# A change to a kernel

A Trainium2 kernel in raw Bass. Each change is traced through the code before it is run; then its result is given, and at the end why.

## The inputs

From the reference program:

~~~python
kernel_name = 'mk_adj_resnorm_d4_adj_r2_c87d3d'
~~~

The reference program's inputs, by name, type and shape:

~~~text
x: float32 [128, 64, 384]
adj: float32 [128, 64, 64]
L0_gnn_Wq: float32 [384, 384]
L0_gnn_Wk: float32 [384, 384]
L0_gnn_Wv: float32 [384, 384]
L0_gnn_bv: float32 [384]
L0_gnn_Wo: float32 [384, 384]
L0_gnn_bo: float32 [384]
L1_gnn_Wq: float32 [384, 384]
L1_gnn_bq: float32 [384]
L1_gnn_Wk: float32 [384, 384]
L1_gnn_bk: float32 [384]
L1_gnn_Wv: float32 [384, 384]
L1_gnn_bv: float32 [384]
L1_gnn_beta: float32 []
L2_gnn_Wl: float32 [2, 384, 384]
L2_gnn_bl: float32 [2, 384]
L2_gnn_Ws: float32 [2, 384, 384]
L2_gnn_bs: float32 [2, 384]
L2_gnn_Wr: float32 [2, 384, 384]
L2_gnn_br: float32 [2, 384]
L2_gnn_ln_w: float32 [2, 384]
L2_gnn_ln_b: float32 [2, 384]
L3_gnn_Wq: float32 [384, 384]
L3_gnn_Wk: float32 [384, 384]
L3_gnn_Wv: float32 [384, 384]
L3_gnn_bv: float32 [384]
L3_gnn_Wo: float32 [384, 384]
L3_gnn_bo: float32 [384]
~~~

## The kernel

This version passes the check below. Parts that the changes do not touch are left out, as marked.

~~~python
from contextlib import ExitStack
import concourse.bass as bass
from concourse import mybir
F32 = mybir.dt.float32
F32R = mybir.dt.float32r
ALU = mybir.AluOpType
ACT = mybir.ActivationFunctionType
AX = mybir.AxisListType
P = 128
NODES = 64
D = 384
KT = D // P
HEADS = 12
PAIRS = HEADS // 2
GPU = P // NODES
UNITS = 4
# ... lines 17 to 22 left out
def counted(value):
    return not isinstance(value, int) or value > 0
def inside(index, count):
    return not isinstance(index, int) or 0 <= index < count
def over_groups(eng, groups, group, peeled=1):
# ... lines 28 to 36 left out
def spread(src):
    return src.rearrange("(i k c) (a f) -> i a c k f", k=4 * UNITS, c=32, a=4)
def blocks(raw):
    return raw[:, :, :].rearrange("p t n -> p (t n)").rearrange("p (k f) -> p k f", f=D // 4)
class Shared:
    def __init__(self, nc, ctx, first_mat, first_rows):
        def sb(name, shape, dt=F32):
            return ctx.enter_context(nc.sbuf_tensor(name, shape, dt))
        self.ones = sb("ones", [P, P])
        self.ident = sb("ident", [P, P])
        self.mhalf = sb("mhalf", [P, 1])
        self.minus = sb("minus", [P, 1])
        self.epst = sb("epst", [P, 1])
        self.epsi = sb("epsi", [P, 1])
        self.v2 = [sb(f"v2{b}", [P, UNITS * GPU, PAIRS, 64]) for b in range(2)]
        self.even_odd = sb("even_odd", [P, 2])
        self.raw = [sb(f"raw{m}", [P, KT, D]) for m in range(4)]
        self.W = [sb(f"w{m}", [P, 2, KT, D], F32R) for m in range(4)]
        self.xa = [sb(f"xa{b}", [P, 4 * UNITS, D // 4]) for b in range(2)]
        self.xF = [sb(f"xF{b}", [P, KT, ROWS]) for b in range(2)]
        self.yo = [sb(f"yo{b}", [P, D]) for b in range(2)]
        self.s_out = [nc.alloc_semaphore(f"s_out{b}") for b in range(2)]
        self.xT = [sb(f"xT{b}", [P, 2, KT, ROWS], F32R) for b in range(2)]
        self.s_xa = [nc.alloc_semaphore(f"s_xa{b}") for b in range(2)]
        self.dve_turn, self.act_x, self.low_x, self.dve_wt, self.act_w, self.dve_w = (
            nc.alloc_semaphore(x) for x in ("dve_turn", "act_x", "low_x", "dve_wt", "act_w", "dve_w"))
        self.s_raw = [nc.alloc_semaphore(f"s_raw{m}") for m in range(4)]
# ... lines 64 to 92 left out
    def load_matrix(self, queue, m, mat, turned, parts=range(4)):
# ... lines 94 to 97 left out
        for a in parts:
            q = slice(32 * a, 32 * a + 32)
            if turned:
                part = mat.rearrange("(k c) (a f) -> a c k f", c=32, a=4)[a]
                queue.dma_start(blocks(self.raw[m])[q, :, :], part).then_inc(self.s_raw[m], 16)
            else:
                part = mat.rearrange("(a t r) n -> a r t n", a=4, r=32)[a]
                queue.dma_start(self.raw[m][q, :, :], part).then_inc(self.s_raw[m], 16)
            self.loads[m] += 16
    def load(self, sp, mats, turned, free=None):
        for m, mat in enumerate(mats):
            if free:
# ... lines 110 to 120 stand in the diff
            return ctx.enter_context(nc.sbuf_tensor(f"{tag}_{name}", shape, F32))
        self.qT = [sb(f"qT{b}", [P, KT, ROWS]) for b in range(count)]
        self.k2 = [sb(f"k2{b}", [P, KT, 2, ROWS]) for b in range(count)]
# ... lines 124 to 129 stand in the diff
    def sb(self, name, shape, dt=F32):
        return self.ctx.enter_context(self.nc.sbuf_tensor(f"{self.tag}_{name}", shape, dt))
    def ps(self, name, shape):
        return self.ctx.enter_context(self.nc.psum_tensor(f"{self.tag}_{name}", shape, F32))
    def sem(self, name):
        self.sems.append(self.nc.alloc_semaphore(f"{self.tag}_{name}"))
        return self.sems[-1]
def attention_pass(nc, tag, src, dst, adj, me, keys, scale, wo, bv, bo, beta, edge_factor, groups, shared, nxt):
    units = groups * UNITS
    adj_g = adj.rearrange("(i u p) k -> i p u k", u=UNITS, p=P)
    src_u = src.rearrange("(i u p) d -> i u p d", u=UNITS, p=P)
    dst_u = dst.rearrange("(i u p) d -> i u p d", u=UNITS, p=P)
    with ExitStack() as ctx:
        a = Pass(nc, ctx, tag)
        W = me.W
        rb, wb = me.rows_base, me.w_base
        ident, raw, s_raw = shared.ident, shared.raw, shared.s_raw
        mhalf, epst = shared.mhalf, shared.epst
        loaded = [64, 64, 64, 16] if me.k == 0 else list(shared.loads)
# ... lines 149 to 151 left out
        xa, xF, xT, s_xa = shared.xa, shared.xF, shared.xT, shared.s_xa
        dve_turn, act_x, low_x = shared.dve_turn, shared.act_x, shared.low_x
        dve_wt, act_w, dve_w = shared.dve_wt, shared.act_w, shared.dve_w
        wt = [a.sb(f"wt{b}", [P, D]) for b in range(2)] if nxt and nxt.turned else None
        edge = [a.sb(f"edge{b}", [P, UNITS, NODES]) for b in range(2)]
        off = a.sb("off", [P, UNITS, NODES])
        sbias = [a.sb(f"sbias{b}", [P, UNITS, NODES]) for b in range(2)]
        ready = me.keys is not None
        follows = nxt is not None and nxt.keys is not None
        next_biases = nxt.row_biases if follows else None
        own_keys = Keys(nc, ctx, f"{tag}_more", 2 - len(keys.qT), False)
        qT, k2 = keys.qT + own_keys.qT, keys.k2 + own_keys.k2
        v2, even_odd = shared.v2, shared.even_odd
        sc = [a.sb(f"sc{b}", [P, HEADS, NODES]) for b in range(2)]
        pr = [a.sb(f"pr{b}", [P, HEADS, NODES]) for b in range(2)]
# ... lines 167 to 170 left out
        xr = [a.sb(f"xr{b}", [P, D]) for b in range(2)]
        res = [a.sb(f"res{b}", [P, D]) for b in range(2)]
        ln = [a.sb(f"ln{b}", [P, 12]) for b in range(2)]
        yo, s_out = shared.yo, shared.s_out
        out_base = 16 * (units // 2) * me.k
        ps_s = a.ps("ps_s", [P, 2 * 512])
        logits = ps_s[:, 8:8 + HEADS * HEAD_STEP].rearrange("p (h x) -> p h x", x=HEAD_STEP)
        ps_t = a.ps("ps_t", [P, 2 * 512])
        ps_o = a.ps("ps_o", [P, 512])
        ps_y = a.ps("ps_y", [P, 512])
        ps_p = [a.ps(f"ps_p{b}", [P, 512]) for b in range(2)]
        s_small = a.sem("s_small")
        c_zero = a.sem("c_zero")
# ... lines 184 to 190 stand in the diff
        dve_off, dve_bias, dve_kb, dve_sc, dve_mx, dve_mn, dve_sum, dve_inv, dve_o = (
            a.sem(x) for x in ("dve_off", "dve_bias", "dve_kb", "dve_sc", "dve_mx", "dve_mn",
                               "dve_sum", "dve_inv", "dve_o"))
        dve_m0, dve_rinv, dve_res, dve_bn, dve_mv, act_nm, ready_y = (
            a.sem(x) for x in ("dve_m0", "dve_rinv", "dve_res", "dve_bn", "dve_mv", "act_nm", "act_y"))
        pool_sub, pool_p, pool_ve, pool_rs, pool_v, pool_xr, pool_res = (
            a.sem(x) for x in ("pool_sub", "pool_p", "pool_ve", "pool_rs", "pool_v", "pool_xr", "pool_res"))
# ... lines 198 to 206 left out
        BANKS = (0, 1) * 5 if wo else (0, 1, 2, 0, 1, 2, 0, 1, 2, 1)
        def exists(i, pos):
            return inside(i, groups) if AHEAD[pos][0] == "v" else inside(i + 1, groups + (1 if follows else 0))
# ... lines 210 to 215 left out
        def bank_of(pos):
            return (*ps_p, ps_y)[BANKS[pos]]
        def user_before(i, pos):
            bank = BANKS[pos]
            while True:
# ... lines 221 to 223 left out
                if BANKS[pos] == bank:
# ... lines 225 to 227 left out
        def steps_at(i, s, later):
            if not nxt or not isinstance(i, int):
                return ()
            return tuple(j for j in range(steps) if units - 6 + j // 2 + later == i * UNITS + s)
        def has_rows(g):
            return inside(g, groups + (2 if nxt else 0))
        block = ctx.enter_context(nc.Block())
        @block.sync
        def _(sp):
            def rows_in(g, gpar):
                if not has_rows(g):
                    return
                if counted(rb + KT * (g - 1)):
                    sp.wait_ge(dve_turn, rb + KT * (g - 1))
                for j in range(4):
                    part = nxt.src_x[g - groups, j] if isinstance(g, int) and g >= groups else me.src_x[g, j]
                    sp.dma_start(xa[gpar][32 * j:32 * j + 32, :, :], part).then_inc(s_xa[gpar], 16)
            if me.k == 0:
                shared.load_matrix(sp, 1, me.mats[1], True)
                rows_in(1, 1)
                shared.load_matrix(sp, 3, me.mats[3], False)
# ... lines 249 to 255 left out
            for j, b in enumerate(next_biases or ()):
                sp.dma_start(keys.qkb[:, j, :], b.rearrange("(t p) -> p t", p=P),
# ... lines 258 to 261 left out
            if nxt:
                shared.load(sp, nxt.mats, nxt.turned, lambda m: sp.wait_ge(dve_w, wb + KT * min(m + 1, 3)))
            def rows(n, i, s):
                if inside(n, units):
# ... lines 266 to 268 left out
            def store(n, i, s):
                if inside(n, units):
                    sp.wait_ge(ready_y, n + 1)
                    sp.dma_start(dst_u[i, s], yo[s % 2][:, :]).then_inc(s_out[s % 2], 16)
            def group(i, pair, par):
                for s in range(UNITS):
                    n = i * UNITS + s
                    if s == 0 and inside(i + 1, groups):
# ... lines 277 to 293 left out
            if nxt is None:
# ... lines 295 to 297 left out
        def _(pool):
            def rstd(n, b):
                if inside(n, units):
# ... lines 301 to 304 left out
            def value_bias(n, par, s):
                pool.wait_ge(act_v, n + 1)
                got = v2[par][:, GPU * s:GPU * s + GPU, :, :]
                nc.gpsimd.tensor_tensor(got, got, bvs[:, :, :].unsqueeze(1).to_broadcast([P, GPU, PAIRS, 64]),
                                        ALU.add).then_inc(pool_v, 1)
            def output_bias(n, count, b):
                if not inside(n, units) or bo is None:
# ... lines 312 to 314 left out
            def add_rows(n, count, b):
                if not inside(n, units):
# ... lines 317 to 322 left out
            def rows_low(g, gpar, t):
                if not has_rows(g) or isinstance(g, int) and KT * g + t < me.tiles_split:
                    return
                pool.wait_ge(act_x, rb + KT * g + t + 1)
                nc.gpsimd.tensor_tensor(xT[gpar][:, 1, t, :], xF[gpar][:, t, :], xT[gpar][:, 0, t, :].bitcast(F32),
                                        ALU.subtract).then_inc(low_x, 1)
            for g in range(2):
                if me.k == 0 and g == 0:
# ... lines 331 to 333 left out
                if me.k == 0 and g == 1:
                    nc.gpsimd.memset(v2[g][:, :, :, :], 0.0).then_inc(shared.c_v2, 1)
                if me.k == 4 and g == 0:
                    nc.gpsimd.memset(v2[0][:, 6:8, :, :], 0.0).then_inc(shared.c_v2, 1)
            if me.k == 4:
                nc.gpsimd.memset(v2[1][:, :, :, :], 0.0).then_inc(shared.c_v2, 1)
            pool.wait_ge(s_small, 16 * n_small)
            def group(i, pair, par):
                for s in range(UNITS):
# ... lines 343 to 349 left out
                    if counted(2 * (n - 1)):
                        pool.wait_ge(pe_t, 2 * (n - 1))
                    nc.gpsimd.tensor_tensor(pr[b][:, :, :], sc[b][:, :, :],
                                            st[b][:, 0, :].unsqueeze(2).to_broadcast([P, HEADS, NODES]),
# ... lines 354 to 360 left out
                    nc.gpsimd.tensor_tensor(pr[b][:, :, :], pr[b][:, :, :],
                                            st[b][:, 5, :].unsqueeze(2).to_broadcast([P, HEADS, NODES]),
# ... lines 363 to 373 left out
        def _(pe):
            def output_weights():
                pe.wait_ge(s_raw[3], loaded[3])
                for t in range(KT):
                    for o in range(KT):
                        last = nc.tensor.transpose((ps_o, ps_y, ps_t)[t][:, o * P:(o + 1) * P],
                                                   raw[3][:, o, t * P:(t + 1) * P], ident[:, :])
                    last.then_inc(pe_wo, 1)
            def ahead(i, par, pos):
                if not exists(i, pos):
                    return
                bank = bank_of(pos)
                at, (kind, o) = user_before(i, pos)
                if kind == "v":
                    if counted(UNITS * at + o + 1):
                        pe.wait_ge(act_v, UNITS * at + o + 1)
# ... lines 390 to 394 left out
                if kind == "k" and o == 0:
                    pe.wait_ge(act_x, rb + KT * (i + 2))
                    pe.wait_ge(low_x, rb + KT * (i + 2))
                rows = xT[par] if kind == "v" else xT[1 - par]
                if isinstance(i, int) and (i, o) == (0 if kind == "v" else -1, 0):
                    pe.wait_ge(dve_w, wb + KT * ("kqv".index(kind) + 1))
                if isinstance(i, int) and kind != "v" and (i, o) == (groups - 1, 0):
                    pe.wait_ge(dve_w, nxt.w_base + KT * ("kq".index(kind) + 1))
                if kind == "v":
                    for c, (l, r) in enumerate(SPLIT):
                        for t in range(KT):
                            last = nc.tensor.matmul(bank[:, :D], rows[:, l, t, o * P:(o + 1) * P], W[2][:, r, t, :],
                                                    start=c + t == 0, stop=c == 2 and t == KT - 1)
                else:
                    m = "kq".index(kind)
                    for c, (l, r) in enumerate(SPLIT):
                        for t in range(KT):
                            last = nc.tensor.matmul(bank[:, :], W[m][:, l, t, o * P:(o + 1) * P], rows[:, r, t, :],
                                                    start=c + t == 0, stop=c == 2 and t == KT - 1)
                last.then_inc(pe_p, 1)
            def scores_may(n, i, s):
                if not inside(n, units):
# ... lines 417 to 419 left out
            def scores(n, par, s):
                for t in range(KT):
                    for g in range(GPU):
                        for r in range(2):
                            c, q = s * P + g * NODES, slice(64 * r, 64 * r + 64)
                            h = PAIRS * r + 2 * t
                            last = nc.tensor.matmul(logits[g * NODES:(g + 1) * NODES, h:h + 2, :NODES],
                                                    qT[par][q, t, c:c + NODES], k2[par][q, t, :, c:c + NODES],
                                                    start=True, stop=True)
                last.then_inc(pe_s, 1)
            def probs_T(n, b):
                if not inside(n, units):
                    return
                pe.wait_ge(pool_p if wo else act_e, n + 1)
                if wo and isinstance(n, int) and n == 0:
                    pe.wait_ge(dve_wo, KT)
                for h in range(PAIRS):
# ... lines 437 to 439 left out
                    last = nc.tensor.transpose(ps_t[:, h * P:(h + 1) * P], pr[b][:, 2 * h:2 * h + 2, :], ident[:, :])
                    if h in (3, 5):
                        last.then_inc(pe_t, 1)
            def values(n, par, s):
                if not inside(n, units):
# ... lines 445 to 454 left out
                for t in range(KT):
                    for r in range(2):
                        for g in range(GPU):
                            if not wo:
                                h = 2 * t + r
                                last = nc.tensor.matmul(ps_o[g * NODES:(g + 1) * NODES, h * 64:(h + 1) * 64],
                                                        pT[s % 2][:, KT * r + t, g * NODES:(g + 1) * NODES],
                                                        v2[par][:, GPU * s + g, h, :], start=True, stop=True)
                                continue
                            last = nc.tensor.matmul(ps_o[64 * r:64 * r + 64, t * P + g * NODES:t * P + (g + 1) * NODES],
                                                    v2[par][:, GPU * s + g, 2 * t + r, :],
                                                    pT[s % 2][:, KT * r + t, g * NODES:(g + 1) * NODES],
                                                    start=True, stop=True)
                last.then_inc(pe_o, 1)
            def output(n, b):
                if not inside(n, units) or not wo:
# ... lines 471 to 474 left out
                for c, (l, r) in enumerate(((0, 0), (0, 1), (1, 0))):
                    if l:
                        pe.wait_ge(dve_o, n + 1)
                    for t in range(KT):
                        last = nc.tensor.matmul(ps_y[:, :D], oT[b][:, l, t, :], W[3][:, r, t, :],
                                                start=c + t == 0, stop=c == 2 and t == KT - 1)
                last.then_inc(pe_y, 1)
# ... lines 482 to 488 left out
            def group(i, pair, par):
                for s in range(UNITS):
                    n = i * UNITS + s
                    ppar, ps = (par, s - 2) if s >= 2 else (1 - par, s + 2)
                    if s == 0:
                        pe.wait_ge(dve_w, wb + steps)
                        if isinstance(i, int) and i < 2:
# ... lines 496 to 500 left out
                    values(n - 2, ppar, ps)
                    fill(i, par, s, 0)
                    following = (n + 1, i, s + 1) if s < UNITS - 1 else (n + 1, i + 1, 0)
                    if not wo and not BETWEEN[s][2]:
                        scores_may(*following)
                    probs_T(n - 1, 1 - s % 2)
                    fill(i, par, s, 1)
                    if wo or BETWEEN[s][2]:
                        scores_may(*following)
                    output(n - 2, ps % 2)
# ... lines 511 to 516 stand in the diff
            values(units - 1, 1, UNITS - 1)
            output(units - 1, 1)
        @block.scalar
        def _(act):
            def weight_high(feed, step, bank):
                m, t = divmod(step, KT)
                if feed.turned:
                    act.wait_ge(dve_wt, feed.wt_base + step + 1)
                else:
                    act.wait_ge(s_raw[m], (loaded if feed is me else shared.loads)[m])
                got = bank[:, :D] if feed.turned else raw[m][:, t, :]
                nc.scalar.activation(feed.W[m][:, 0, t, :], got, ACT.Copy).then_inc(act_w, 1)
            def output_weight_high(t):
                act.wait_ge(pe_wo, t + 1)
                nc.scalar.activation(W[3][:, 0, t, :], (ps_o, ps_y, ps_t)[t][:, :D], ACT.Copy).then_inc(act_wo, 1)
            def rows_high(g, gpar, t):
                if not has_rows(g) or isinstance(g, int) and KT * g + t < me.tiles_split:
                    return
                act.wait_ge(dve_turn, rb + KT * g + t + 1)
                if counted(g - 1):
                    act.wait_ge(pe_p, turned_by_now(g - 2))
                nc.scalar.activation(xT[gpar][:, 0, t, :], xF[gpar][:, t, :], ACT.Copy).then_inc(act_x, 1)
            def taken(g, gpar, idx, bank):
                act.wait_ge(pe_p, made(g - 1, 4 + idx) if idx < 6 else made(g, idx - 6))
                if idx < 6:
                    m, o = (1, idx) if idx < 3 else (0, idx - 3)
                    biased = next_biases if isinstance(g, int) and g == groups else me.row_biases
                    if biased and isinstance(g, int) and g == groups and idx == 0:
                        act.wait_ge(dve_kb, 2)
                    if inside(g - 2, groups):
                        if counted(UNITS * (g - 1)):
                            act.wait_ge(pe_s, UNITS * (g - 1))
                    if m == 0:
                        if biased:
                            i = nc.scalar.activation(qT[gpar][:, o, :], bank[:, :], ACT.Identity, bias=keys.qkb[:, 0, o:o + 1])
                        else:
                            i = nc.scalar.activation(qT[gpar][:, o, :], bank[:, :], ACT.Copy)
                    else:
                        for j in range(2):
                            if biased:
                                i = nc.scalar.activation(k2[gpar][:, o, j, :], bank[:, :], ACT.Identity,
                                                         bias=keys.kbm[:, j, o:o + 1], scale=even_odd[:, j:j + 1])
                            else:
                                i = nc.scalar.activation(k2[gpar][:, o, j, :], bank[:, :], ACT.Copy,
# ... lines 561 to 563 left out
                    else:
                        i.then_inc(act_first if isinstance(g, int) and g < 2 else act_last[gpar], 1)
                else:
                    u = idx - 6
                    if counted(UNITS * (g - 2) + u + 1):
                        act.wait_ge(pe_o, UNITS * (g - 2) + u + 1)
                    for g2 in range(GPU):
                        for odd in range(2):
                            got = bank[g2 * NODES:(g2 + 1) * NODES, :D].rearrange("p (h o d) -> p h o d", o=2, d=32)
                            i = nc.scalar.activation(v2[gpar][64 * odd:64 * odd + 64, GPU * u + g2, :, 32 * odd:32 * odd + 32],
                                                     got[:, :, odd, :], ACT.Copy)
                    i.then_inc(act_v, 1)
            def ahead(i, par, pos):
                if exists(i, pos):
                    kind, o = AHEAD[pos]
                    if me.k == 0 and kind == "v" and o == 0 and isinstance(i, int) and i < 2:
                        act.wait_ge(shared.c_v2, i + 1)
                    if me.k == 4 and kind == "v" and isinstance(i, int) and (i, o) in ((0, 3), (1, 0)):
# ... lines 582 to 589 left out
            if me.k == 0:
                shared.load_matrix(act, 2, me.mats[2], True)
            for t in range(KT):
                rows_high(0, 0, t)
            if me.k == 0:
                for step in range(steps):
                    weight_high(me, step, w_bank(step))
# ... lines 597 to 606 left out
            def probs_T(n, b):
                if not inside(n, units):
                    return
                for half, (lo, hi) in enumerate(((0, 4), (4, 6))):
                    act.wait_ge(pe_t, 2 * n + half + 1)
                    if counted(n - 1):
                        act.wait_ge(pe_o, n - 1)
# ... lines 614 to 618 left out
            def values(n, b):
                if not inside(n, units) or not wo:
                    return
                act.wait_ge(pe_o, n + 1)
                if counted(n - 1):
                    act.wait_ge(pe_y, n - 1)
# ... lines 625 to 628 left out
            def normed(n, count, b):
                if not inside(n, units):
# ... lines 631 to 641 left out
            def group(i, pair, par):
                for s in range(UNITS):
# ... lines 644 to 654 left out
                    for step in steps_at(i, s, 1):
                        act.wait_ge(pe_p, dead(step // KT))
                        weight_high(nxt, step, wt and wt[step % 2])
# ... lines 658 to 668 left out
        def _(dve):
            nc.vector.memset(bvs[:, :, :], 0.0).then_inc(c_zero, 1)
            def weight_turned(feed, step, bank, banks):
                m, t = divmod(step, KT)
                if not feed.turned:
                    return
                dve.wait_ge(s_raw[m], (loaded if feed is me else shared.loads)[m])
                if step >= banks:
                    dve.wait_ge(dve_w, feed.w_base + step - banks + 1)
                nc.vector.transpose(bank[:, :D], blocks(raw[m])[:, :, 32 * t:32 * t + 32]).then_inc(dve_wt, 1)
            def weight_low(feed, step, bank):
                m, t = divmod(step, KT)
                dve.wait_ge(act_w, feed.w_base + step + 1)
                got = bank[:, :D] if feed.turned else raw[m][:, t, :]
                nc.vector.tensor_tensor(feed.W[m][:, 1, t, :], got, feed.W[m][:, 0, t, :].bitcast(F32),
                                        ALU.subtract).then_inc(dve_w, 1)
            def output_weight_low(t):
                dve.wait_ge(act_wo, t + 1)
                nc.vector.tensor_tensor(W[3][:, 1, t, :], (ps_o, ps_y, ps_t)[t][:, :D], W[3][:, 0, t, :].bitcast(F32),
                                        ALU.subtract).then_inc(dve_wo, 1)
            def rows_turned(g, gpar, t):
                if not has_rows(g) or isinstance(g, int) and KT * g + t < me.tiles_turned:
                    return
                dve.wait_ge(s_xa[gpar], 64 * (8 * me.k + gpair(g, gpar) + 1))
                if counted(rb + KT * (g - 2) + t + 1):
                    dve.wait_ge(act_x, rb + KT * (g - 2) + t + 1)
                    dve.wait_ge(low_x, rb + KT * (g - 2) + t + 1)
                nc.vector.transpose(xF[gpar][:, t, :], xa[gpar][:, :, 32 * t:32 * t + 32]).then_inc(dve_turn, 1)
            def gpair(g, gpar):
                return g // 2 if isinstance(g, int) else pi[0] + 1
            pi = [0]
            def edges(g, pair, gpar):
                if not inside(g, groups):
# ... lines 702 to 711 left out
            def softmax_max(n, par, s):
                b = s % 2
                dve.wait_ge(pe_s, n + 1)
# ... lines 715 to 717 left out
                nc.vector.scalar_tensor_tensor(
                    out=sc[b][:, :, :], in0=logits[:, :, :NODES], scalar=scale,
                    in1=sbias[par][:, s, :].unsqueeze(1).to_broadcast([P, HEADS, NODES]), op0=ALU.mult, op1=ALU.add,
# ... lines 721 to 748 left out
            def low_part(n, b):
                if not inside(n, units):
                    return
                if not wo:
                    dve.wait_ge(pe_o, n + 1)
# ... lines 754 to 764 left out
            def residual(n, count, b):
                if not inside(n, units):
                    return
                if wo:
                    dve.wait_ge(pe_y, n + 1)
# ... lines 770 to 780 left out
            def next_key_biases():
                dve.wait_ge(s_small, 16 * n_small)
                for j in range(2):
                    nc.vector.tensor_scalar(keys.kbm[:, j, :], keys.qkb[:, 1, :], even_odd[:, j:j + 1], 0.0,
# ... lines 785 to 789 left out
            if me.k == 0:
                for m in range(3):
                    for step in range(m * KT, m * KT + KT):
                        weight_turned(me, step, w_bank(step), 4)
                    for step in range(m * KT, m * KT + KT):
                        weight_low(me, step, w_bank(step))
# ... lines 796 to 802 left out
            def group(i, pair, par):
                ni[0], pi[0] = i, pair
                for s in range(UNITS):
# ... lines 806 to 816 left out
                    for step in steps_at(i, s, 1):
                        weight_low(nxt, step, wt and wt[step % 2])
                    for step in steps_at(i, s, 0):
                        weight_turned(nxt, step, wt and wt[step % 2], 2)
                if next_biases and isinstance(i, int) and i == 1:
# ... lines 822 to 830 left out
def digcn_pass(nc, tag, dst, adj, me, row_biases, ln_scale, ln_shift, residual_src, groups, shared, nxt):
    units = groups * UNITS
# ... lines 833 to 838 left out
    with ExitStack() as ctx:
        a = Pass(nc, ctx, tag)
        W = me.W
        rb, wb = me.rows_base, me.w_base
# ... lines 843 to 846 left out
        sides = a.sb("sides", [P, GPU, D])
        wt = [a.sb(f"wt{b}", [P, D]) for b in range(3)]
        after = a.sb("after", [P, P])
        before = a.sb("before", [P, P])
        same = a.sb("same", [P, NODES])
        halves = a.sb("halves", [P, 2, NODES])
        xa, hF, hT, s_xa = shared.xa, shared.xF, shared.xT, shared.s_xa
        dve_turn, act_x, pool_x = shared.dve_turn, shared.act_x, shared.low_x
        dve_wt, act_w, dve_w = shared.dve_wt, shared.act_w, shared.dve_w
        edge = [a.sb(f"edge{b}", [P, UNITS, NODES]) for b in range(2)]
        u1 = a.sb("u1", [P, UNITS, NODES])
        u2 = a.sb("u2", [P, UNITS, NODES])
        u4 = a.sb("u4", [P, UNITS, NODES])
        u6 = a.sb("u6", [P, UNITS, NODES])
        st = a.sb("st", [P, 6, UNITS])
        diag = [a.sb(f"diag{b}", [P, UNITS]) for b in range(2)]
        wide = a.sb("wide", [P, UNITS, 2, NODES])
        aT = [a.sb(f"aT{b}", [P, UNITS, P]) for b in range(2)]
        hlr = [a.sb(f"hlr{b}", [P, GPU, D]) for b in range(2)]
        hs = [a.sb(f"hs{b}", [P, D]) for b in range(2)]
        ln = [a.sb(f"ln{b}", [P, 22]) for b in range(2)]
        lent = [v[:, :, :, :].rearrange("p u h d -> p (u h d)") for v in shared.v2]
        c0, c1, c2, xr = ([lent[1][:, (2 * k + b) * D:(2 * k + b + 1) * D] for b in range(2)] for k in range(4))
        c3 = [lent[0][:, (6 + b) * D:(7 + b) * D] for b in range(2)]
        def outer(n, b):
            return c1[b] if isinstance(n, int) and n == units - 1 else c3[b]
        yo, s_out = shared.yo, shared.s_out
# ... lines 874 to 883 stand in the diff
        s_xr = [a.sem(f"s_xr{b}") for b in range(2)]
        s_small, c_mask, c_held = a.sem("s_small"), a.sem("c_mask"), a.sem("c_held")
        pe_h, pe_u, pe_a, pe_c = (a.sem(x) for x in ("pe_h", "pe_u", "pe_a", "pe_c"))
        act_h, act_e, act_a, act_z, act_y = (
            a.sem(x) for x in ("act_h", "act_e", "act_a", "act_z", "act_y"))
        dve_s, dve_u, dve_mx, dve_sum, dve_dsum, dve_deps, dve_rs, dve_wide, dve_pk, dve_dg = (
            a.sem(x) for x in ("dve_s", "dve_u", "dve_mx", "dve_sum", "dve_dsum", "dve_deps",
                               "dve_rs", "dve_wide", "dve_pk", "dve_dg"))
        dve_c, dve_bn, dve_mv, dve_g, dve_o, dve_bn2, dve_mv2 = (
            a.sem(x) for x in ("dve_c", "dve_bn", "dve_mv", "dve_g", "dve_o", "dve_bn2", "dve_mv2"))
        pool_h, pool_d, pool_pick, pool_ve, pool_rs, pool_res, pool_ve2, pool_rs2, pool_nb2 = (
            a.sem(x) for x in ("pool_h", "pool_d", "pool_pick", "pool_ve", "pool_rs", "pool_res", "pool_ve2", "pool_rs2",
                               "pool_nb2"))
        follows = nxt.keys is not None
        pe_next, act_next = a.sem("pe_next"), a.sem("act_next")
# ... lines 899 to 904 stand in the diff
        masks = 7
        items = {LEFT: 0, RIGHT: 1, SELF: 2}
        def has_rows(g):
            return inside(g, groups + 2)
        UNIT_OF_STEP = (3, 4, 5, *range(units - 8, units - 2))
        def steps_at(i, s, later):
            if not isinstance(i, int):
                return ()
            return tuple(j for j, n in enumerate(UNIT_OF_STEP) if n + later == i * UNITS + s)
        block = ctx.enter_context(nc.Block())
        @block.sync
        def _(sp):
            def rows_in(g, gpar):
                if not has_rows(g):
                    return
                sp.wait_ge(dve_turn, rb + KT * (g - 1))
                for j in range(4):
                    part = nxt.src_x[g - groups, j] if isinstance(g, int) and g >= groups else me.src_x[g, j]
# ... lines 923 to 925 left out
            sp.dma_start(own[:, :], row_biases[SELF].to_broadcast([P, D])).then_inc(s_small, 16)
            for g in range(GPU):
                for m in (LEFT, RIGHT):
                    half = (g + m) % 2
                    sp.dma_start(sides[half * NODES:(half + 1) * NODES, g, :],
                                 row_biases[m].to_broadcast([NODES, D])).then_inc(s_small, 16)
# ... lines 932 to 936 left out
            shared.load(sp, nxt.mats, nxt.turned)
            def rows(n, i, s):
                if inside(n, units):
# ... lines 940 to 942 left out
            def store(n, s):
                if inside(n, units):
                    sp.wait_ge(act_y, n + 1)
                    sp.dma_start(dst_n[n], yo[s % 2][:, :]).then_inc(s_out[s % 2], 16)
            def group(i, pair, par):
                for s in range(UNITS):
                    n = i * UNITS + s
                    if s == 1 and inside(i + 1, groups) and not (isinstance(i, int) and i == 0):
# ... lines 951 to 966 left out
        def _(pool):
# ... lines 968 to 971 left out
            nc.gpsimd.tensor_tensor(same[:, :], ident[:, 0:NODES], ident[:, NODES:P], ALU.add).then_inc(c_mask, 1)
            pool.wait_ge(c_mask, 3)
            for g in range(GPU):
                q = slice(g * NODES, (g + 1) * NODES)
# ... lines 976 to 978 left out
            def attention(g, gpar, step):
                if not inside(g, groups):
# ... lines 981 to 987 left out
                elif step == 2:
# ... lines 989 to 992 left out
                    nc.gpsimd.tensor_tensor(u6[:, :, :], u4[:, :, :], same[:, :].unsqueeze(1).to_broadcast([P, UNITS, NODES]),
                                            ALU.mult).then_inc(pool_pick, 1)
            def gpair(g, gpar):
                return g // 2 if isinstance(g, int) else pi[0] + (1 if gpar == 0 else 0)
            pi = [0]
            def rstd(n, b, eps, at, ready, ve, rs):
                if inside(n, units):
# ... lines 1000 to 1003 left out
            def outer_norm(n, b):
                if inside(n, units) and ends:
# ... lines 1006 to 1012 left out
            def add_rows(n, count, b):
                if inside(n, units) and ends:
# ... lines 1015 to 1017 left out
            def rows_low(g, gpar, tiles=range(KT)):
                if not has_rows(g):
                    return
                for t in tiles:
                    if isinstance(g, int) and KT * g + t < me.tiles_split:
                        continue
                    pool.wait_ge(act_x, rb + KT * g + t + 1)
                    nc.gpsimd.tensor_tensor(hT[gpar][:, 1, t, :], hF[gpar][:, t, :], hT[gpar][:, 0, t, :].bitcast(F32),
# ... lines 1026 to 1054 left out
            inner_norm(units - 1, 1)
            add_rows(units - 2, units // 2 - 1, 0)
            outer_norm(units - 3, 1)
            add_rows(units - 1, units // 2 - 1, 1)
            outer_norm(units - 2, 0)
            if ends:
                pool.wait_ge(act_y, units - 2)
            outer_norm(units - 1, 1)
# ... lines 1063 to 1080 stand in the diff
                pe.wait_ge(dve_wide, g + 1)
                if counted(g):
                    pe.wait_ge(act_a, g)
                for u in range(UNITS):
                    last = nc.tensor.transpose(ps_a[:, u * P:(u + 1) * P], wide[:, u, :, :], ident[:, :])
                last.then_inc(pe_a, 1)
            def project(n, i, gpar, s, m):
                if s == 0 and m == LEFT:
                    pe.wait_ge(act_x, rb + KT * (i + 1))
                    pe.wait_ge(pool_x, rb + KT * (i + 1))
                if isinstance(n, int) and n == 0:
# ... lines 1092 to 1097 left out
                for c, (l, r) in enumerate(SPLIT):
                    for t in range(KT):
                        last = nc.tensor.matmul(ps_h[m][:, :D], hT[gpar][:, l, t, s * P:(s + 1) * P], W[m][:, r, t, :],
                                                start=c + t == 0, stop=c == 2 and t == KT - 1)
                last.then_inc(pe_h, 1)
            def context(n, gpar, s):
                if not inside(n, units):
                    return
                pe.wait_ge(pool_h, n + 1)
                if counted(ga[0]):
                    pe.wait_ge(act_a, ga[0])
                if counted(n):
                    pe.wait_ge(dve_c, n)
                for g in range(GPU):
                    q = slice(g * NODES, (g + 1) * NODES)
# ... lines 1113 to 1119 stand in the diff
                    if s:
                        ppar, ps, ga[0] = par, s - 1, i + 1
                    else:
                        ppar, ps, ga[0] = 1 - par, UNITS - 1, i
# ... lines 1124 to 1130 stand in the diff
                        attention_T(i)
            def next_keys(pos):
                if not follows:
                    return
                kind, o = NEXT[pos]
                m = "kq".index(kind)
                if pos < 2:
                    pe.wait_ge(*((dve_u, groups), (act_a, groups))[pos])
                else:
                    pe.wait_ge(act_next, pos - 1)
                if o == 0:
                    pe.wait_ge(act_x, rb + KT * (groups + 1))
                    pe.wait_ge(pool_x, rb + KT * (groups + 1))
                    pe.wait_ge(dve_w, nxt.w_base + KT * (m + 1))
                for c, (l, r) in enumerate(SPLIT):
                    for t in range(KT):
                        i = nc.tensor.matmul(next_bank(pos)[:, :], nxt.W[m][:, l, t, o * P:(o + 1) * P], hT[0][:, r, t, :],
                                             start=c + t == 0, stop=c == 2 and t == KT - 1)
                i.then_inc(pe_next, 1)
            over_groups(pe, groups, group)
# ... lines 1151 to 1156 stand in the diff
        def _(act):
            def weight_high(step):
                m, t = divmod(step, KT)
                act.wait_ge(dve_wt, nxt.wt_base + step + 1)
                nc.scalar.activation(nxt.W[m][:, 0, t, :], wt[step % 3][:, :], ACT.Copy).then_inc(act_w, 1)
            def rows_high(g, gpar, t):
                if not has_rows(g) or isinstance(g, int) and KT * g + t < me.tiles_split:
                    return
                act.wait_ge(dve_turn, rb + KT * g + t + 1)
                if counted(g - 1):
                    act.wait_ge(pe_h, 3 * UNITS * (g - 1))
                nc.scalar.activation(hT[gpar][:, 0, t, :], hF[gpar][:, t, :], ACT.Copy).then_inc(act_x, 1)
            def attention(g, gpar, step):
                if not inside(g, groups):
# ... lines 1171 to 1176 left out
                else:
                    act.wait_ge(pe_a, g + 1)
                    nc.scalar.activation(aT[gpar][:, :, :], ps_a[:, :].rearrange("p (u q) -> p u q", u=UNITS),
                                         ACT.Copy).then_inc(act_a, 1)
            def left_right(n, b, m):
# ... lines 1182 to 1184 left out
                for g in range(GPU):
                    half = (g + m) % 2
                    i = nc.scalar.activation(hlr[b][half * NODES:(half + 1) * NODES, g, :],
                                             ps_h[m][g * NODES:(g + 1) * NODES, :D], ACT.Copy)
                i.then_inc(act_h, 1)
            def relu(n, count, b):
                if not inside(n, units):
# ... lines 1192 to 1201 left out
            def normed(n, count, b):
                if inside(n, units) and ends:
# ... lines 1204 to 1230 left out
            def next_taken(pos):
# ... lines 1232 to 1235 left out
                if kind == "k":
                    for j in range(2):
                        i = nc.scalar.activation(nxt.keys.k2[0][:, o, j, :], next_bank(pos)[:, :], ACT.Copy,
                                                 scale=shared.even_odd[:, j:j + 1])
                else:
                    i = nc.scalar.activation(nxt.keys.qT[0][:, o, :], next_bank(pos)[:, :], ACT.Copy)
# ... lines 1242 to 1255 left out
        def _(dve):
            def weight_turned(step):
                m, t = divmod(step, KT)
                dve.wait_ge(s_raw[m], shared.loads[m])
                if step >= 3:
                    dve.wait_ge(dve_w, nxt.w_base + step - 2)
                nc.vector.transpose(wt[step % 3][:, :], blocks(raw[m])[:, :, 32 * t:32 * t + 32]).then_inc(dve_wt, 1)
            def weight_low(step):
                m, t = divmod(step, KT)
                dve.wait_ge(act_w, nxt.w_base + step + 1)
                nc.vector.tensor_tensor(nxt.W[m][:, 1, t, :], wt[step % 3][:, :], nxt.W[m][:, 0, t, :].bitcast(F32),
                                        ALU.subtract).then_inc(dve_w, 1)
            def rows_turned(g, gpar, t):
# ... lines 1269 to 1276 stand in the diff
            def gpair(g, gpar):
                return g // 2 if isinstance(g, int) else pi[0] + 1
            pi = [0]
            def attention(g, gpar, step):
# ... lines 1281 to 1287 stand in the diff
                        dve.wait_ge(act_e, g)
                    nc.vector.tensor_tensor(u1[:, :, :], products_all, st[:, 0, :].unsqueeze(2).to_broadcast([P, UNITS, NODES]),
                                            ALU.subtract).then_inc(dve_u, 1)
                elif step == 1:
                    dve.wait_ge(act_e, g + 1)
                    nc.vector.tensor_reduce(st[:, 1, :], u2[:, :, :], AX.X, ALU.add).then_inc(dve_sum, 1)
                elif step == 2:
                    dve.wait_ge(pool_d, g + 1)
# ... lines 1296 to 1302 left out
                elif step == 3:
# ... lines 1304 to 1306 left out
                    for u in range(UNITS):
                        i = nc.vector.scalar_tensor_tensor(out=wide[:, u, :, :],
                                                           in0=u4[:, u, :].unsqueeze(1).to_broadcast([P, 2, NODES]),
# ... lines 1310 to 1316 left out
            def itself(n, b):
                if not inside(n, units):
# ... lines 1319 to 1321 left out
            def context(n, g, gpar, s):
                if not inside(n, units):
# ... lines 1324 to 1335 left out
            def inner_norm(n, b):
                if not inside(n, units):
                    return
                dve.wait_ge(dve_mv, n + 1)
                nc.vector.scalar_tensor_tensor(out=c1[b][:, :], in0=c0[b][:, :], scalar=ln[b][:, 6:7], in1=ps_gain[:, :D],
# ... lines 1341 to 1347 left out
            def outer_stats(n, b):
                if not inside(n, units) or not ends:
# ... lines 1350 to 1361 left out
            nc.vector.tensor_copy(ps_gain[:, :D], wt[0][:, :]).then_inc(c_held, 1)
# ... lines 1363 to 1397 left out
def graph_layers(nc, ins, out):
# ... lines 1399 to 1401 left out
    groups = x.shape[0] // ROWS
    kept = [nc.dram_tensor(f"rows{k}", (x.shape[0], D), F32, kind="Internal").ap() for k in range(4)]
    y = out.rearrange("b n d -> (b n) d")
    l0, l1, l2, l3 = (lambda k, layer=layer: ins[f"L{layer}_gnn_{k}"] for layer in range(4))
    w0 = [l0(k) for k in ("Wk", "Wq", "Wv", "Wo")]
    w1 = [l1(k) for k in ("Wk", "Wq", "Wv")]
    w2 = [[l2(m)[k] for m in ("Wl", "Wr", "Ws")] for k in range(2)]
    w3 = [l3(k) for k in ("Wk", "Wq", "Wv", "Wo")]
    ctx = ExitStack()
    shared = Shared(nc, ctx, w0[0], x)
    near = ExitStack()
# ... lines 1413 to 1419 stand in the diff
    attention_pass(nc, "l1", kept[0], kept[1], adj, feeds[1], keys,
                   float(D // HEADS) ** -0.5, False, l1("bv"), None, l1("beta"), None, groups,
                   shared, feeds[2])
    near.close()
    last = ExitStack()
    keys = feeds[4].keys = Keys(nc, last, "late", 1, False)
    between = ExitStack()
    feeds[3].W = [between.enter_context(nc.sbuf_tensor(f"second{m}", [P, 2, KT, D], F32R)) for m in range(3)]
    for k in range(2):
        digcn_pass(nc, f"l2{k}", kept[2 + k], adj, feeds[2 + k],
                   [l2(m)[k:k + 1, :] for m in ("bl", "br", "bs")], l2("ln_w")[k:k + 1, :], l2("ln_b")[k:k + 1, :],
                   kept[1] if k else None, groups, shared, feeds[3 + k])
    between.close()
    attention_pass(nc, "l3", kept[3], y, adj, feeds[4], keys, float(D) ** -0.5,
                   True, l3("bv"), l3("bo"), None, 1.0, groups, shared, None)
    last.close()
    ctx.close()
# ... lines 1437 to 1455 left out
~~~

## The check

Each version is built for the chip and then run in the instruction-level simulator with its race detector on. The run must end, and the outputs must be finite and agree with the reference within bounds. A version can fail by a data race, a semaphore race, a deadlock, NaN or inf, wrong values, a read of memory that it has not written, or a refusal by the build. The simulator fills memory that was never written with NaN and refuses most reads of bytes that still belong to an earlier tile.

## Change 1, to the kernel above

~~~diff
--- before.py
+++ after.py
@@ -110,11 +110,13 @@
                 free(m)
             self.load_matrix(sp, m, mat, turned)
 class Feed:
-    def __init__(self, k, src, mats, turned, W, turned_before, tiles_turned, tiles_split, row_biases=None, keys=None):
+    def __init__(self, k, src, mats, turned, W, turned_before, tiles_turned, tiles_split, row_biases=None, keys=None,
+                 products=False):
         self.k, self.src_x, self.mats, self.turned, self.W = k, spread(src), mats, turned, W
         self.rows_base, self.w_base, self.wt_base = KT * 16 * k, 3 * KT * k, 3 * KT * turned_before
         self.tiles_turned, self.tiles_split = tiles_turned, tiles_split
         self.row_biases, self.keys = row_biases, keys
+        self.products = products
 class Keys:
     def __init__(self, nc, ctx, tag, count, biased):
         def sb(name, shape):
@@ -124,6 +126,14 @@
         if biased:
             self.qkb = sb("qkb", [P, 2, KT])
             self.kbm = sb("kbm", [P, 2, KT])
+def row_products(nc, bank, hF):
+    for u in range(UNITS):
+        for t in range(KT):
+            for b in range(GPU):
+                q = slice(u * P + b * NODES, u * P + (b + 1) * NODES)
+                last = nc.tensor.matmul(bank[b * NODES:(b + 1) * NODES, u * NODES:(u + 1) * NODES],
+                                        hF[:, t, q], hF[:, t, q], start=t == 0, stop=t == KT - 1)
+    return last
 class Pass:
     def __init__(self, nc, ctx, tag):
         self.nc, self.ctx, self.tag, self.sems = nc, ctx, tag, []
@@ -184,7 +194,7 @@
         pe_wo, act_wo, dve_wo = a.sem("pe_wo"), a.sem("act_wo"), a.sem("dve_wo")
         s_edge = [a.sem(f"s_edge{b}") for b in range(2)]
         s_xr = [a.sem(f"s_xr{b}") for b in range(2)]
-        pe_p, pe_s, pe_t, pe_o, pe_y = (a.sem(x) for x in ("pe_p", "pe_s", "pe_t", "pe_o", "pe_y"))
+        pe_p, pe_s, pe_t, pe_o, pe_y, pe_u = (a.sem(x) for x in ("pe_p", "pe_s", "pe_t", "pe_o", "pe_y", "pe_u"))
         act_qk, act_v, act_e, act_pT, act_o = (
             a.sem(x) for x in ("act_qk", "act_v", "act_e", "act_pT", "act_o"))
         act_first, act_last = a.sem("act_first"), [a.sem(f"act_last{b}") for b in range(2)]
@@ -511,6 +521,10 @@
                     fill(i, par, s, 2)
             scores_may(0, 0, 0)
             over_groups(pe, groups, group)
+            if nxt and nxt.products:
+                pe.wait_ge(dve_turn, rb + KT * (groups + 1))
+                pe.wait_ge(act_v, units)
+                row_products(nc, ps_p[0], xF[0]).then_inc(pe_u, 1)
             values(units - 2, 1, UNITS - 2)
             probs_T(units - 1, 1)
             output(units - 2, 0)
@@ -874,10 +888,10 @@
         out_base = 16 * (units // 2) * me.k
         ps_h = [a.ps(f"ps_h{m}", [P, 512]) for m in range(3)]
         ps_c = a.ps("ps_c", [P, 512])
+        ps_gain = a.ps("ps_gain", [P, 512])
+        ps_a = a.ps("ps_a", [P, 512])
         ps_u = a.ps("ps_u", [P, 512])
-        ps_a = a.ps("ps_a", [P, 512])
         products_all = ps_u[:, :UNITS * NODES].rearrange("p (u c) -> p u c", u=UNITS)
-        ps_gain = a.ps("ps_gain", [P, 512])
         ps_shift = a.ps("ps_shift", [P, 512])
         held = ps_gain[:, D:].rearrange("p (j c) -> p j c", j=2)
         s_edge = [a.sem(f"s_edge{b}") for b in range(2)]
@@ -899,6 +913,7 @@
         NEXT = (("k", 0), ("k", 1), ("k", 2), ("q", 0), ("q", 1), ("q", 2))
         def next_bank(pos):
             return (ps_u, ps_a)[pos % 2]
+        first_u = 1 if me.products else 0
         n_small = 1 + 4 + 2
         taken = 2
         steps = 3 * KT
@@ -1063,18 +1078,12 @@
         @block.tensor
         def _(pe):
             def products(g, gpar):
-                if not inside(g, groups):
+                if not inside(g, groups + (1 if nxt.products else 0)):
                     return
                 pe.wait_ge(dve_turn, rb + KT * (g + 1))
                 if counted(g):
                     pe.wait_ge(dve_u, g)
-                for u in range(UNITS):
-                    for t in range(KT):
-                        for b in range(GPU):
-                            q = slice(u * P + b * NODES, u * P + (b + 1) * NODES)
-                            last = nc.tensor.matmul(ps_u[b * NODES:(b + 1) * NODES, u * NODES:(u + 1) * NODES],
-                                                    hF[gpar][:, t, q], hF[gpar][:, t, q], start=t == 0, stop=t == KT - 1)
-                last.then_inc(pe_u, 1)
+                row_products(nc, ps_u, hF[gpar]).then_inc(pe_u, 1)
             def attention_T(g):
                 if not inside(g, groups):
                     return
@@ -1113,7 +1122,8 @@
                     last = nc.tensor.matmul(ps_c[q, :D], aT[gpar][:, s, q], hlr[s % 2][:, g, :], start=True, stop=True)
                 last.then_inc(pe_c, 1)
             ga = [0]
-            products(0, 0)
+            if not me.products:
+                products(0, 0)
             def group(i, pair, par):
                 for s in range(UNITS):
                     n = i * UNITS + s
@@ -1124,7 +1134,7 @@
                     project(n, i, par, s, LEFT)
                     project(n, i, par, s, RIGHT)
                     context(n - 1, ppar, ps)
-                    if s == 1:
+                    if s == 1 and not (isinstance(i, int) and i == groups - 1):
                         products(i + 1, 1 - par)
                     project(n, i, par, s, SELF)
                     if s == 0:
@@ -1151,6 +1161,7 @@
             ga[0] = groups
             next_keys(0)
             context(units - 1, 1, UNITS - 1)
+            products(groups, 0)
             for pos in range(1, len(NEXT)):
                 next_keys(pos)
         @block.scalar
@@ -1269,8 +1280,8 @@
                 if not has_rows(g) or isinstance(g, int) and KT * g + t < me.tiles_turned:
                     return
                 dve.wait_ge(s_xa[gpar], 64 * (8 * me.k + gpair(g, gpar) + 1))
-                if counted(g - 1):
-                    dve.wait_ge(pe_u, g - 1)
+                if counted(g - 1 - first_u):
+                    dve.wait_ge(pe_u, g - 1 - first_u)
                 dve.wait_ge(act_x, rb + KT * (g - 2) + t + 1)
                 dve.wait_ge(pool_x, rb + KT * (g - 2) + t + 1)
                 nc.vector.transpose(hF[gpar][:, t, :], xa[gpar][:, :, 32 * t:32 * t + 32]).then_inc(dve_turn, 1)
@@ -1281,7 +1292,8 @@
                 if not inside(g, groups):
                     return
                 if step == 0:
-                    dve.wait_ge(pe_u, g + 1)
+                    if counted(g + 1 - first_u):
+                        dve.wait_ge(pe_u, g + 1 - first_u)
                     nc.vector.tensor_reduce(st[:, 0, :], products_all, AX.X, ALU.max).then_inc(dve_mx, 1)
                     dve.wait_ge(dve_mx, g + 1)
                     if counted(g):
@@ -1413,7 +1425,8 @@
     keys = Keys(nc, near, "early", 2, True)
     feeds = [Feed(0, x, w0, True, shared.W, 0, 0, 0),
              Feed(1, kept[0], w1, False, shared.W, 1, 6, 6, (l1("bq"), l1("bk")), keys),
-             Feed(2, kept[1], w2[0], True, shared.W, 1, 6, 6), Feed(3, kept[2], w2[1], True, None, 2, 6, 3),
+             Feed(2, kept[1], w2[0], True, shared.W, 1, 6, 6, products=True),
+             Feed(3, kept[2], w2[1], True, None, 2, 6, 3, products=True),
              Feed(4, kept[3], w3, True, shared.W, 3, 6, 3)]
     attention_pass(nc, "l0", x, kept[0], adj, feeds[0], keys, float(D) ** -0.5,
                    True, l0("bv"), l0("bo"), None, 2.0, groups, shared, feeds[1])
~~~

### Trace

1. Hunks in order.
 - `Feed`: new flag `products`, default False.
 - `row_products`: the matmul nest moved out, writing columns 0..255 of a given bank from an `hF`/`xF` buffer.
 - Attention semaphores: `pe_u` added under the pass tag.
 - Attention PE tail: waits on `dve_turn` and `act_v`, then `row_products(nc, ps_p[0], xF[0])` with an increment of `pe_u`.
 - digcn PSUM: order becomes `ps_h` x3, `ps_c`, `ps_gain`, `ps_a`, `ps_u`, `ps_shift`.
 - `first_u` is 1 if `me.products`, else 0.
 - digcn `products`: allowed range grows by one when `nxt.products`. `products(0, 0)` is skipped when `me.products`, the call in the last group is dropped, and `products(groups, 0)` is added in the tail.
 - DVE: both `pe_u` waits are lowered by `first_u`.
 - Feeds 2 and 3 get `products=True`.

2. Banks. Attention allocates `ps_s` (0,1), `ps_t` (2,3), `ps_o` (4), `ps_y` (5), `ps_p` (6,7). The new digcn order gives `ps_h` 0,1,2, `ps_c` 3, `ps_gain` 4, `ps_a` 5, `ps_u` 6, `ps_shift` 7. All eight banks are used in both, so `ps_p[0]` and `ps_u` are physically the same bank when each pass returns its banks at exit. Pass 2 to pass 3 keeps bank 6 for `ps_u`.

3. Is the right group in `xF[0]` at the end of l1? `rows_base = KT * 16 * k` gives 16 groups per pass. `has_rows` covers groups 16 and 17, taken from `nxt.src_x[0]` and `[1]`. Group 16 has parity 0. The wait `rb + KT * (groups + 1)` is rb+51, hence groups 0..16 turned. The next writer of `xF[0]` would be group 18, which does not exist in this pass. In the next pass it is group 2. The source data is correct.

4. Can that wait hang? PE now waits before `values(units - 2, ...)`. Where DVE calls `rows_turned` is left out. When l0 is followed by keys, the same `ahead` code makes PE wait inside group 15 for `act_x` at `rb + KT * (i + 2)` = rb+51, and `act_x` of group 16 itself follows `dve_turn`. So in l0 the turn of group 16 cannot depend on PE's tail. The printed lines show no branch moving it for l1. `rows_high` needs only `pe_p` of group 14, issued long before. No cycle appears.

5. Is bank 6 free then? With `wo` False the banks cycle 0,1,2,0,1,2,0,1,2,1. `made(g - 1, 4 + idx)` and `made(g, idx - 6)` place v at positions 0..3 and k/q of the next group at 4..9. In group 15, `exists` removes k/q because feed 2 has no keys, so v units 60..63 are the last users. `act_v >= units` is 64, and `i.then_inc(act_v, 1)` sits on the last copy of each unit. ScalarE is strict FIFO, so earlier k/q copies are behind it as well. Next weights go through SBUF `wt` because feed 2 is turned. Does ACT reach `act_v` 64 without the PE tail? Its copy of unit 63 asks `pe_o >= 4*(15-2)+3+1 = 56`, and PE has issued `values` through unit 61. Nearby ACT `probs_T` work on unit 62 needs `pe_t` for 62, issued in the last iteration, and `pe_o` 61. Closed.

6. Do the starts clear useful accumulation? `row_products` is the former nest: for each `u`, both halves b=0 and b=1 start at t=0 in different quadrants (partitions 0..63 and 64..127), then continue for t=1,2. A later u's start clears bits only, and the finished data of earlier u stays. The Trainium skill's PSUM page states that bits, not data, are cleared and that quadrants are independent. Operands are fp32 SBUF into fp32 PSUM, legal for TensorE.

7. Counts in pass 2 (`first_u` = 1). PE: `products(1, 1)` at i=0, s=1 waits `dve_turn` rb+6 and `dve_u` 1, then makes `pe_u` 1. A middle `products(8)` makes 8. `products(15)` at i=14 makes 15. The tail `products(16, 0)` makes 16. DVE step 0: g=0 has no wait; g=1 waits 1; g=8 waits 8; g=15 waits 15. All match. `rows_turned(g)` must follow products of g-2, which is `pe_u` value g-1-first_u: g=2 gives 0 (product 0 was in the former pass), g=3 waits 1, g=16 waits 14, g=17 waits 15. All exact.

8. Pass 3: `me.products` True, so again `first_u` = 1; `nxt.products` False, so the tail `products(16, 0)` returns. `next_keys` uses `ps_u` and `ps_a`. `next_keys(0)` still waits `dve_u` groups and `next_keys(1)` `act_a` groups, before writing. The bank of `ps_u` moved, but the name moved with it. In pass 2, `follows` is False, so `next_keys` does not touch bank 6.

9. Tail of pass 2. `products(16, 0)` waits `dve_turn` rb+51 and `dve_u` 16, so DVE has finished its last read of `ps_u`. Can DVE stop before `dve_u` 16? Step 0 of group 15 needs `pe_u` 15, issued at i=14. Turning group 16 needs `pe_u` 14, plus `act_x` and `pool_x` of group 14; `rows_high` for 14 needs `pe_h` of groups up to 12. `context(units - 1)` is issued before the new wait, so DVE work on unit 63 is fed. No cycle is seen.

10. Did dropping the last group's call lose anything? For i=15 the old call returned at `inside(16, 15+1)`. Now it is merely deferred to the tail. It relies on the last group being a peeled integer; `over_groups(..., peeled=1)` has its body left out, but other code compares `i` with `groups - 1` the same way.

11. Who orders the carried result with its reader? In pass 3 DVE reads `products_all` for g=0 with no `pe_u` wait. In pass 2 the producing matmuls are PE's last instructions and nothing inside the pass waits for that `pe_u` increment. So order rests on the end of `nc.Block()` and of the pass, and so does the clearing of `pe_u`. PSUM banks and pass-private SBUF are already reused under new names by different engines at each pass change, which needs a full join there. The lines at the pass ends are left out, so whether the join drains PE is not shown. The same point covers `xF[0]`: DVE's turn of group 2 in pass 3 overwrites it with no `pe_u` wait.

12. Who wrote the bytes under the new name? `l1_ps_p0` is written and the digcn `ps_u` reads them. Physically they are written, finite fp32 values. A tracker keyed on the allocation rather than on bytes would object. These are raw tensors with fixed addresses, and no printed instruction releases or poisons a bank at exit.

13. Does anything in the next pass write bank 6 before DVE's read? `ps_gain` (4) gets the setup copy and `held` is in that bank too. The printed first PE writes are `ps_h`. `products(1)` waits `dve_u` 1, after the read. Some setup lines are left out.

14. Weighing. Counts, parities and banks all agree. The riskiest access is DVE's first read of `products_all` in passes 2 and 3, in pass 3 closed only by the join at the end of the former block. In l1 the products are followed by `values`, `probs_T` and more on PE, which others wait for; in pass 2 they are last, so that is the weaker place. The forecast is a pass, with a race or a refused cross-name read as what could spoil it.

Verdict before the run: it passes the check (chance of passing: 77 in 100).

### Result

The version read memory that it had not written, or went out of bounds.

~~~text
RuntimeError: Attempt to read data for psum tensor l20_ps_u (id: 19) accessed memory that's potentially conflicting with
  - l1_ps_p0 (line 143, 
~~~

## Trying a fix

Step 12 names it: `l1_ps_p0`, allocated at its line 143, holds the products, but pass 2 reads tensor `l20_ps_u` (id 19), a different allocation. The message is cut after that line. `l20_ps_u` to `l21_ps_u` repeats the slip. One allocation outliving all passes cures both.

~~~diff
--- before.py
+++ after.py
@@ -51,4 +51,5 @@
         self.v2 = [sb(f"v2{b}", [P, UNITS * GPU, PAIRS, 64]) for b in range(2)]
         self.even_odd = sb("even_odd", [P, 2])
+        self.row_bank = ctx.enter_context(nc.psum_tensor("row_bank", [P, 512], F32))
         self.raw = [sb(f"raw{m}", [P, KT, D]) for m in range(4)]
         self.W = [sb(f"w{m}", [P, 2, KT, D], F32R) for m in range(4)]
@@ -189,5 +190,5 @@
         ps_o = a.ps("ps_o", [P, 512])
         ps_y = a.ps("ps_y", [P, 512])
-        ps_p = [a.ps(f"ps_p{b}", [P, 512]) for b in range(2)]
+        ps_p = [shared.row_bank, a.ps("ps_p1", [P, 512])]
         s_small = a.sem("s_small")
         c_zero = a.sem("c_zero")
@@ -891,5 +892,5 @@
         ps_gain = a.ps("ps_gain", [P, 512])
         ps_a = a.ps("ps_a", [P, 512])
-        ps_u = a.ps("ps_u", [P, 512])
+        ps_u = shared.row_bank
         products_all = ps_u[:, :UNITS * NODES].rearrange("p (u c) -> p u c", u=UNITS)
         ps_shift = a.ps("ps_shift", [P, 512])
~~~

Writer and reader now share one live tensor at both pass changes. Each pass allocates seven further banks, so the total stays eight. No count changes. What remains is the order between PE's last products in pass 2 and DVE's first read in pass 3, which rests on the end of `nc.Block()` and of the pass; `keys` likely crosses the same join already. A race there could have been hidden by the first fault, but a pass is more likely. Chance of passing: 84 in 100.

The patched version passed the check.

The run confirms that one tensor, allocated before the first pass and held to the end of the last, removes the fault for the check; the patched version was not run on a chip. The same instructions run with the same waits and counts; only the tensor that they name, and with it the placement of the banks, can change. The patch therefore only quiets the check. No overlap or part of the change is given up. The l20 to l21 carry ran in the same patch, so it was not tested alone. The order between PE's last products in pass 2 and DVE's first read in pass 3 still rests on the end of `nc.Block()` and of the pass.

## Why change 1 failed

The rule that decides the case is that the simulator refuses most reads of bytes that still belong to an earlier tile, and DVE's read of `products_all` is one that it refuses. It comes from the check's description and the message.

Before the change, `products(0, 0)` wrote each pass's own `ps_u`, and DVE waited `pe_u` at `g + 1` before reading it. Every read therefore followed a write to the same tensor.

By the printed order of allocations, the bank held the right products in the failing version too.

On a chip. Only the checker objects to this; by the code and the pages no harm to the result on a chip follows (not run).

The trace in hindsight. Step 12 went wrong. It put the right question, wrote "A tracker keyed on the allocation rather than on bytes would object", then closed with "no printed instruction releases or poisons a bank at exit". It assumed that fixed addresses satisfy the check. Two printed facts decide against it: `ps_p` and `ps_u` come from separate `a.ps` calls in separate passes, and with `first_u = 1` the first read of `products_all` follows no write through `ps_u`.

Step 11 made the pass boundary the main risk. The run stopped on ownership, and the patched version keeps the same boundary. Step 2's bank sums hold for physical placement but settle nothing about ownership. Step 14 named a refused cross-name read yet still forecast a pass.

To carry over. When a change carries data across two scopes that each allocate their own tensor, check that the first read goes through the tensor that was written; an equal bank or address does not satisfy this simulator.
